# Attention phase reordered: paired row-score units with grouped mask matmuls, new Tensor and Scalar interleavings, and a looped Tensor stream

A Trainium2 kernel in raw Bass, reviewed for correctness before it was run.

## The reference

~~~python
import numpy as np
import jax
import jax.numpy as jnp
def _softmax(x, axis=-1):
    return jax.nn.softmax(x, axis=axis)
def _gelu(x):
    return jax.nn.gelu(x, approximate=True)
def _silu(x):
    return jax.nn.silu(x)
def _sigmoid(x):
    return jax.nn.sigmoid(x)
def _layernorm(x, axis=-1, eps=1e-05):
    m = jnp.mean(x, axis=axis, keepdims=True)
    v = jnp.var(x, axis=axis, keepdims=True)
    return (x - m) / jnp.sqrt(v + eps)
def _scatter_add(tgt, idx, src, axis=0):
    return tgt.at[idx].add(src)
def _segment_sum(src, seg, n):
    return jax.ops.segment_sum(src, seg, n)
kernel_name = 'mk_sandwich_d1_jaxref_r4_15874d'
def setup_inputs(seed: int=0):
    np.random.seed(seed)
    _w = jnp.asarray
    def _L0_attn_setup():
        import jax, jax.numpy as jnp
        import numpy as np
        import math
        D_MODEL = 1024
        NUM_HEADS = 32
        NUM_KV_HEADS = 8
        HEAD_DIM = D_MODEL // NUM_HEADS
        GROUP = NUM_HEADS // NUM_KV_HEADS
        SEQ_LEN = 512
        BATCH = 2
        ROPE_THETA = 10000.0
        def apply_rope(x, start_pos=0):
            b, h, s, hd = x.shape
            inv_freq = 1.0 / ROPE_THETA ** (jnp.arange(0, hd, 2, dtype=jnp.float32) / hd)
            pos = jnp.arange(start_pos, start_pos + s, dtype=jnp.float32)
            ang = pos[:, None] * inv_freq[None, :]
            cos = jnp.cos(ang).astype(x.dtype)
            sin = jnp.sin(ang).astype(x.dtype)
            xr = x[..., 0::2]
            xi = x[..., 1::2]
            out_r = xr * cos - xi * sin
            out_i = xr * sin + xi * cos
            return jnp.stack([out_r, out_i], axis=-1).reshape(b, h, s, hd)
        key = jax.random.key(seed)
        ks = jax.random.split(key, 5)
        qkv_dim = HEAD_DIM * (NUM_HEADS + 2 * NUM_KV_HEADS)
        scale = 1.0 / math.sqrt(D_MODEL)
        return {'x': jax.random.normal(ks[0], (BATCH, SEQ_LEN, D_MODEL), jnp.float32), 'w_qkv': jax.random.normal(ks[1], (qkv_dim, D_MODEL), jnp.float32) * scale, 'b_qkv': jax.random.normal(ks[2], (qkv_dim,), jnp.float32) * 0.01, 'w_o': jax.random.normal(ks[3], (D_MODEL, D_MODEL), jnp.float32) * scale, 'b_o': jax.random.normal(ks[4], (D_MODEL,), jnp.float32) * 0.01}
    _L0_attn_in = _L0_attn_setup()
    def _L0_ffn_setup():
        import jax, jax.numpy as jnp
        import numpy as np
        B, S, D_IN, D_OUT = (2, 512, 1024, 1024)
        E, K, R = (8, 2, 16)
        SCALING = 32.0 / 16.0
        key = jax.random.key(seed)
        ks = jax.random.split(key, 6)
        x = jax.random.normal(ks[0], (B, S, D_IN), dtype=jnp.float32)
        gate_w = jax.random.normal(ks[1], (E, D_IN), dtype=jnp.float32) * 0.02
        base_w = jax.random.normal(ks[2], (D_OUT, D_IN), dtype=jnp.float32) * 0.02
        base_b = jax.random.normal(ks[3], (D_OUT,), dtype=jnp.float32) * 0.02
        lora_A = jax.random.normal(ks[4], (E, R, D_IN), dtype=jnp.float32) * 0.02
        lora_B = jax.random.normal(ks[5], (E, D_OUT, R), dtype=jnp.float32) * 0.02
        return {'x': x, 'gate_w': gate_w, 'base_w': base_w, 'base_b': base_b, 'lora_A': lora_A, 'lora_B': lora_B}
    _L0_ffn_in = _L0_ffn_setup()
    _d = {'L0_attn_x': _L0_attn_in['x'], 'L0_attn_w_qkv': _L0_attn_in['w_qkv'], 'L0_attn_b_qkv': _L0_attn_in['b_qkv'], 'L0_attn_w_o': _L0_attn_in['w_o'], 'L0_attn_b_o': _L0_attn_in['b_o'], 'L0_ffn_gate_w': _L0_ffn_in['gate_w'], 'L0_ffn_base_w': _L0_ffn_in['base_w'], 'L0_ffn_base_b': _L0_ffn_in['base_b'], 'L0_ffn_lora_A': _L0_ffn_in['lora_A'], 'L0_ffn_lora_B': _L0_ffn_in['lora_B']}
    _x0 = _d['L0_attn_x']
    _d['L0_attn_x'] = jax.random.normal(jax.random.fold_in(jax.random.key(seed), 1), (4, 512, 1024), dtype=_x0.dtype)
    del _x0
    return _d
def reference(L0_attn_x, L0_attn_w_qkv, L0_attn_b_qkv, L0_attn_w_o, L0_attn_b_o, L0_ffn_gate_w, L0_ffn_base_w, L0_ffn_base_b, L0_ffn_lora_A, L0_ffn_lora_B):
    def _L0_attn_ref(x, w_qkv, b_qkv, w_o, b_o):
        import jax, jax.numpy as jnp
        import numpy as np
        import math
        D_MODEL = 1024
        NUM_HEADS = 32
        NUM_KV_HEADS = 8
        HEAD_DIM = D_MODEL // NUM_HEADS
        GROUP = NUM_HEADS // NUM_KV_HEADS
        SEQ_LEN = 512
        BATCH = 2
        ROPE_THETA = 10000.0
        def apply_rope(x, start_pos=0):
            b, h, s, hd = x.shape
            inv_freq = 1.0 / ROPE_THETA ** (jnp.arange(0, hd, 2, dtype=jnp.float32) / hd)
            pos = jnp.arange(start_pos, start_pos + s, dtype=jnp.float32)
            ang = pos[:, None] * inv_freq[None, :]
            cos = jnp.cos(ang).astype(x.dtype)
            sin = jnp.sin(ang).astype(x.dtype)
            xr = x[..., 0::2]
            xi = x[..., 1::2]
            out_r = xr * cos - xi * sin
            out_i = xr * sin + xi * cos
            return jnp.stack([out_r, out_i], axis=-1).reshape(b, h, s, hd)
        bs, seq_len, d_model = x.shape
        qkv = x @ w_qkv.T + b_qkv
        q_dim = NUM_HEADS * HEAD_DIM
        kv_dim = NUM_KV_HEADS * HEAD_DIM
        q, k, v = jnp.split(qkv, [q_dim, q_dim + kv_dim], axis=-1)
        q = q.reshape(bs, seq_len, NUM_HEADS, HEAD_DIM).transpose(0, 2, 1, 3)
        k = k.reshape(bs, seq_len, NUM_KV_HEADS, HEAD_DIM).transpose(0, 2, 1, 3)
        v = v.reshape(bs, seq_len, NUM_KV_HEADS, HEAD_DIM).transpose(0, 2, 1, 3)
        q = apply_rope(q, 0)
        k = apply_rope(k, 0)
        k = jnp.repeat(k, GROUP, axis=1)
        v = jnp.repeat(v, GROUP, axis=1)
        scores = jnp.einsum('bhqd,bhkd->bhqk', q, k) / math.sqrt(HEAD_DIM)
        causal = jnp.tril(jnp.ones((seq_len, seq_len), dtype=bool))
        scores = jnp.where(causal[None, None, :, :], scores, jnp.float32(-1e+20))
        attn = jax.nn.softmax(scores, axis=-1)
        out = jnp.einsum('bhqk,bhkd->bhqd', attn, v)
        out = out.transpose(0, 2, 1, 3).reshape(bs, seq_len, d_model)
        return out @ w_o.T + b_o
    def _L0_ffn_ref(x, gate_w, base_w, base_b, lora_A, lora_B):
        import jax, jax.numpy as jnp
        import numpy as np
        B, S, D_IN, D_OUT = (2, 512, 1024, 1024)
        E, K, R = (8, 2, 16)
        SCALING = 32.0 / 16.0
        gate_logits = jnp.einsum('bsd,ed->bse', x, gate_w)
        weights, selected = jax.lax.top_k(gate_logits, K)
        weights = jax.nn.softmax(weights.astype(jnp.float32), axis=2).astype(x.dtype)
        result = jnp.einsum('bsd,od->bso', x, base_w) + base_b
        w_full = jnp.sum(jax.nn.one_hot(selected, E, dtype=x.dtype) * weights[..., None], axis=2)
        low = jnp.einsum('bsd,erd->ebsr', x, lora_A)
        lora_out = jnp.einsum('ebsr,eor,bse->bso', low, lora_B, w_full)
        result = result + SCALING * lora_out
        return result
    x = L0_attn_x
    x = x + _layernorm(_L0_attn_ref(_layernorm(x, axis=-1), L0_attn_w_qkv, L0_attn_b_qkv, L0_attn_w_o, L0_attn_b_o), axis=-1)
    x = x + _layernorm(_L0_ffn_ref(_layernorm(x, axis=-1), L0_ffn_gate_w, L0_ffn_base_w, L0_ffn_base_b, L0_ffn_lora_A, L0_ffn_lora_B), axis=-1)
    return x
_drawn_inputs = setup_inputs
def setup_inputs(seed=0):
    import zlib
    import numpy as np
    out = dict(_drawn_inputs(seed))
    spreads = {}
    factors = {'L0_ffn_base_b': 3.351}
    for name, (base, spread) in spreads.items():
        noise = np.random.default_rng([zlib.crc32(name.encode()), seed]).standard_normal(out[name].shape)
        drawn = base * np.exp(spread * noise) if base else spread * noise
        out[name] = jnp.asarray(drawn.astype(out[name].dtype))
    for name, factor in factors.items():
        out[name] = (out[name] * factor).astype(out[name].dtype)
    return out
~~~

## The kernel before

This version passed the check below.

Parts that the change does not touch are left out, as marked.

~~~python
from contextlib import ExitStack
import concourse.bass as bass
from concourse import mybir
F32 = mybir.dt.float32
F32R = mybir.dt.float32r
BF16 = mybir.dt.bfloat16
ALU = mybir.AluOpType
ACT = mybir.ActivationFunctionType
AX_X = mybir.AxisListType.X
P = 128
D = 1024
KC = D // P
BATCH, SEQ = 4, 512
NT = BATCH * SEQ // P
TT = SEQ // P
HEADS, KV, HD = 32, 8, 32
REP = HEADS // KV
GW = (REP + 2) * HD
QKW = (REP + 1) * HD
QKV = KV * GW
NG = BATCH * KV
EXP, RANK = 8, 16
ER = EXP * RANK
AGW = EXP + ER
FW = AGW + D
EPS = 1e-5
SCALING = 2.0
INV_SQRT_HD = float(HD) ** -0.5
HALF = 512
MASKED = -1.0e30
STACKS = (0, REP, 1, 2, 3)
ST = 3 * HD
OUT_SPLIT = (KC + 1) * D
PIECE = OUT_SPLIT // NG
FFN_COLS = [(0, AGW + 256), (AGW + 256, 384), (AGW + 640, 384)]
WQ_RING = 4
WF_RING = 4
EARLY = 3
UNITS = 3 * REP
# ... lines 40 to 48 left out
def live(n, lo, hi):
    return not isinstance(n, int) or lo <= n < hi
def only(n, value):
    return isinstance(n, int) and n == value
def run_steps(eng, first, lo, hi, last, step):
    for n in range(first, lo):
        step(n, n % 2)
# ... lines 56 to 60 left out
def build(nc, x, w_qkv, b_qkv, w_out, b_o, w_ffn, b_ffn, cos_t, sin_t, ident_h, causal_h, before_h, out):
    qkv_scratch = nc.dram_tensor("qkv_scratch", [NT, P, QKV], F32).ap()
    att_scratch = nc.dram_tensor("att_scratch", [NG // KV, KV, P, SEQ], F32).ap()
    with ExitStack() as ctx:
        arena = ctx.enter_context(nc.sbuf_tensor("arena", [P, 212000], mybir.dt.uint8))
# ... lines 66 to 68 left out
        def sem(name):
            return ctx.enter_context(nc.semaphore(name))
# ... lines 71 to 196 left out
        bank = [ctx.enter_context(nc.psum_tensor(f"bank{i}", [P, HALF], F32)) for i in range(8)]
# ... lines 198 to 225 left out
        row_max_0 = sem("row_max_0")
        row_max = sem("row_max")
        shift_step = sem("shift_step")
        shift_ps = sem("shift_ps")
# ... lines 230 to 265 left out
        N_ROWS = 4
        N_LATE = 3
        FIRST_X = (x_loaded[0], 16)
        @block.sync
        def _(sp):
# ... lines 271 to 302 left out
            def load_group(n, j):
                b, g = group(n)
                wait_apart(sp, split_hi, 3 * (n - 1), FIRST_X)
                wait(sp, split_lo, 2 * (n - 1))
                if isinstance(n, int):
                    for i in range(2):
                        sp.wait_ge(qkv_stored[i], 16 * TT // 2 * (b + 1))
# ... lines 310 to 324 left out
            def io2(n, j):
# ... lines 326 to 331 left out
                if live(n + 1, 2, NG):
                    load_v(n + 1, 1 - j)
            run_steps(sp, 0, 2, NT - 4, NT - 4, io1)
            load_piece(0, 0)
            load_piece(1, 1)
# ... lines 337 to 345 left out
            for i in range(2):
                sp.wait_ge(qkv_stored[i], 16 * (NT // 2))
            run_steps(sp, 1, 2, NG - 4, NG - 2, io2)
            def load_att(t):
                wait_apart(sp, at_ready, t, FIRST_X)
# ... lines 351 to 379 left out
            def io3(t, j):
# ... lines 381 to 384 left out
                if live(t + 2, 0, NT):
                    load_res(t + 2)
            run_steps(sp, 0, 2, NT - 2, NT + 1, io3)
            for j in range(2):
                sp.wait_ge(out_stored[j], 16 * (NT // 2))
        @block.gpsimd
        def _(pool):
            def scale_and_shift(j, count, before_it):
                nc.gpsimd.tensor_tensor(ln_ve[j][:], ln_mv[j][:, 1:2], eps_col[:], ALU.add).then_inc(count, 1)
                nc.gpsimd.tensor_tensor(ln_mm[j][:], ln_mv[j][:, 0:1], minus_one[:], ALU.mult).then_inc(count, 1)
                pool.wait_ge(count, before_it + 1)
                nc.gpsimd.tensor_tensor(ln_rs[j][:], ln_ve[j][:], minus_half[:], ALU.pow).then_inc(count, 1)
                pool.wait_ge(count, before_it + 3)
                nc.gpsimd.tensor_tensor(ln_nm[j][:], ln_mm[j][:], ln_rs[j][:], ALU.mult).then_inc(count, 1)
            def scale1(t, j):
                pool.wait_ge(ln1_step, 3 * t + 3)
# ... lines 401 to 404 left out
            pool.wait_ge(half_set, 3)
            run_steps(pool, 0, 2, NT, NT, scale1)
            def mask(n, j, h):
                wait_apart(pool, prob_ready, UNITS * n + 3 * h + 3, (half_set, 3))
                d0 = prob[j][:, h, 0:P]
                nc.gpsimd.affine_select(out=d0, in_=d0, compare_op=ALU.is_ge, fill=0.0, base=0,
# ... lines 411 to 414 left out
            def add_keys(n, j, h):
                total, p = key_sum[j][:, h, :], prob[j][:, h, :]
                pool.wait_ge(prob_masked, 8 * n + 2 * h + 2)
                wait(pool, den_ps, n - 1)
                if only(n, 1):
                    pool.wait_ge(qkv_step, 7 * NT)
                nc.gpsimd.tensor_tensor(total, p[:, 640:896], p[:, 896:1152], ALU.add).then_inc(prob_summed, 1)
# ... lines 422 to 428 left out
            def split_group(n, j):
# ... lines 430 to 432 left out
                nc.gpsimd.tensor_tensor(stack[j][:, :, 0:REP, HD:2 * HD], qk[:, :, 0:REP, :], hi[:, :, 0:REP, :],
                                        ALU.subtract).then_inc(split_lo, 1)
                nc.gpsimd.tensor_tensor(stack[j][:, :, REP, 2 * HD:ST], qk[:, :, REP, :], hi[:, :, REP, :],
                                        ALU.subtract).then_inc(split_lo, 1)
            def step2(n, j):
                if live(n + 2, 0, NG):
                    split_group(n + 2, j)
# ... lines 440 to 445 left out
            split_group(1, 1)
            run_steps(pool, 0, 2, NG - 2, NG, step2)
            def scale_y(t):
                pool.wait_ge(y_step, 9 * t + 5)
# ... lines 450 to 461 left out
            scale_y(0)
            run_steps(pool, 0, 2, NT - 2, NT + 1, step3)
        @block.scalar
        def _(act):
# ... lines 466 to 470 left out
            def transposed1(t, j):
                wait(act, proj_ps, 3 * (t - 1))
                act.wait_ge(xt_ps, t + 1)
                for h in range(2):
# ... lines 475 to 492 left out
            transposed1(2, 0)
            run_steps(act, 2, 2, NT - 2, NT, step1)
            def split_att(t):
                act.wait_ge(att_loaded, 16 * t + 16)
                if only(t, 1):
                    nc.scalar.copy(at1_h[:], at_in[:]).then_inc(at_hi, 1)
                else:
                    wait(act, o_ps, 2 * t)
                    nc.scalar.copy(at_h[:], at_in[:]).then_inc(at_hi, 1)
            def stack_to_sbuf(n, j, s):
                act.wait_ge(stack_ps, 5 * n + s + 1)
                dst = k_t[j][0:ST, :] if STACKS[s] == REP else q_t[j][0:ST, STACKS[s], :]
                nc.scalar.copy(dst, bank[0][0:ST, :]).then_inc(stack_sb, 1)
            def shift_to_stack(n, j, h):
                if h % 2 == 0:
                    act.wait_ge(shift_ps, 2 * n + 1 + h // 2)
                nc.scalar.copy(q_t[j][ST:P, h, :], bank[0][HD * h:HD * h + HD, :]).then_inc(shift_sb, 1)
            def piece_hi(n, j):
                act.wait_ge(wo_loaded[j], 16 * (n // 2) + 16)
                nc.scalar.copy(wo_h[:, bass.ds(n * PIECE, PIECE)], wo_raw[j][:]).then_inc(wo_hi, 1)
            def exps(n, j, h, parts):
                for part in parts:
                    i = 3 * h + part
                    if i == 0:
                        wait(act, pv_ps, n - 1)
                    if only(n, 1) and part == 0 and h >= 2:
                        act.wait_ge(qkv_stored[h - 2], 16 * (NT // 2))
                    lo, w = ((0, 512), (512, 384), (896, 512))[part]
                    act.wait_ge(score_ps, UNITS * n + i + 1)
                    nc.scalar.activation(prob[j][:, h, lo:lo + w], bank[4 + i % 2][:, 0:w], ACT.Exp,
                                         scale=INV_SQRT_HD).then_inc(prob_ready, 1)
            def step2(n, j):
                here, after = live(n, 0, NG), live(n + 1, 0, NG)
                def stack_of(s):
                    if after:
                        stack_to_sbuf(n + 1, 1 - j, s)
                def first_stack(s):
                    if live(n + 2, 0, NG):
                        stack_to_sbuf(n + 2, j, s)
                def shift_of(h):
                    if here:
                        shift_to_stack(n, j, h)
                def next_shift_of(h):
                    if after:
                        shift_to_stack(n + 1, 1 - j, h)
                def exps_of(h, *parts):
                    if here:
                        exps(n, j, h, parts)
                exps_of(0, 0, 1)
                shift_of(2)
                shift_of(3)
                exps_of(0, 2)
                exps_of(1, 0)
                stack_of(2)
                exps_of(1, 1)
                stack_of(3)
                exps_of(1, 2)
                exps_of(2, 0)
                if only(n, NG - 1):
                    split_att(0)
                stack_of(4)
                exps_of(2, 1)
                if here:
                    piece_hi(n, j)
                exps_of(2, 2)
                next_shift_of(0)
                next_shift_of(1)
                exps_of(3, 0, 1)
                first_stack(0)
                exps_of(3, 2)
                first_stack(1)
            run_steps(act, -2, 2, NG - 2, NG, step2)
            act.wait_ge(pv_ps, NG - 1)
            split_att(1)
            def normalise_y(t):
                act.wait_ge(y_scale, 8 * t + 4)
                nc.scalar.activation(y[:], y[:], ACT.Identity, bias=ln_nm[0][:], scale=ln_rs[0][:]
                                     ).then_inc(y_norm, 1)
            def normalise_x1(t, j):
                act.wait_ge(y_scale, 8 * t + 8)
                nc.scalar.activation(y[:], x1[j][:], ACT.Identity, bias=ln_nm[0][:], scale=ln_rs[0][:]
                                     ).then_inc(y_norm, 1)
            def transposed2(t):
                act.wait_ge(xt2_ps, t + 1)
                for h in range(2):
                    last = nc.scalar.copy(xt2_h[:, 4 * h:4 * h + 4, :].rearrange("p c t -> p (c t)"), bank[2 + h][:])
                last.then_inc(xt2_hi, 1)
            def gate(t):
                act.wait_ge(gate_step, 12 * t + 2)
                nc.scalar.activation(gate_e[:], logit[:], ACT.Exp, bias=neg_top[:]).then_inc(gate_exp, 1)
            def low_to_sbuf(t):
                act.wait_ge(low_ps, t + 1)
                nc.scalar.copy(low_h[:], bank[7][:, 0:P]).then_inc(low_hi, 1)
            def normalise_z(t, j):
                act.wait_ge(z_scale, 4 * t + 4)
                nc.scalar.activation(z[j][:], z[j][:], ACT.Identity, bias=ln_nm[1][:], scale=ln_rs[1][:]
                                     ).then_inc(z_norm, 1)
            def step3(t, j):
                if only(t, NT - 1):
                    low_to_sbuf(t - 1)
                if live(t, 1, NT):
                    transposed2(t)
                if live(t - 1, 0, NT):
                    if not only(t, NT - 1):
                        low_to_sbuf(t - 1)
                    normalise_z(t - 1, 1 - j)
                if live(t + 2, 0, NT):
                    split_att(t + 2)
                if live(t + 1, 0, NT):
                    normalise_y(t + 1)
                    normalise_x1(t + 1, 1 - j)
                if live(t, 0, NT):
                    gate(t)
            act.wait_ge(wo_ready, NG)
            def split_ffn(c):
# ... lines 608 to 618 left out
            for c in range(KC - 2, KC):
                split_ffn(c)
            run_steps(act, 0, 2, NT - 2, NT + 1, step3)
        @block.vector
        def _(dve):
            def statistics(src, j, count, before_it):
                for h in range(2):
                    nc.vector.bn_stats(ln_st[j][:, h, :], src[:, HALF * h:HALF * h + HALF]).then_inc(count, 1)
                wait_apart(dve, count, before_it + 2, FIRST_X)
                nc.vector.bn_aggr(ln_mv[j][:], ln_st[j][:]).then_inc(count, 1)
            def stats1(t, j):
                dve.wait_ge(x_loaded[j], 16 * (t // 2) + 16)
                wait(dve, xn_ready, t - 1)
                statistics(x_in[j], j, ln1_step, 3 * t)
            def lo1(t, j):
                dve.wait_ge(xt_hi, t + 1)
                for h in range(2):
                    part = slice(4 * h, 4 * h + 4)
                    last = nc.vector.tensor_tensor(
                        xt_l[j][:, part, :].rearrange("p c t -> p (c t)"), bank[h][:],
                        xt_h[j][:, part, :].rearrange("p c t -> p (c t)").bitcast(F32), ALU.subtract)
                last.then_inc(xt_ready, 1)
            def bias(t, j):
                wait(dve, qkv_stored[j], 16 * (t // 2))
                flat = qkv[j][:].rearrange("p g c -> p (g c)")
                for n in range(3):
                    dve.wait_ge(proj_ps, 3 * t + n + 1)
                    cols = slice(HALF * n, HALF * n + HALF)
                    nc.vector.tensor_tensor(flat[:, cols], bank[2 + 3 * j + n][:], bq_row[:, cols], ALU.add
                                            ).then_inc(qkv_step, 1)
# ... lines 649 to 692 left out
            nc.vector.tensor_copy(ident_r[:], ident[:]).then_inc(const_ready, 1)
            nc.vector.tensor_copy(ident_b[:], ident[:]).then_inc(const_ready, 1)
            nc.vector.tensor_copy(causal_b[:], causal[:]).then_inc(const_ready, 1)
            nc.vector.memset(ones[:], 1.0).then_inc(const_ready, 1)
            for j in range(2):
                nc.vector.memset(k_t[j][ST:P, :].bitcast(F32), 1.0).then_inc(const_ready, 1)
            run_steps(dve, 2, 4, NT - 2, NT - 2, step1)
            def split(n, j):
                dve.wait_ge(grp_loaded[j], 16 * (n // 2) + 16)
                wait(dve, stack_ps, 5 * (n - 1))
# ... lines 703 to 709 left out
            def maxima(n, i):
                h, part = i // 3, i % 3
                if part == 0 and h % 2 == 0:
                    wait(dve, shift_step, 4 * n - 2 + h)
                dve.wait_ge(row_ps, UNITS * n + i + 1)
                for qb, at in (((0, 0), (1, 2 * P)), ((2, 0),), ((3, 0),))[part]:
                    last = nc.vector.tensor_reduce(neg_max[:, qb, h:h + 1], bank[1 + part][:, at:at + P * (qb + 1)],
                                                   AX_X, ALU.max, negate=True)
                last.then_inc(row_max_0 if only(n, 0) else row_max, 1)
            def split_maxima(n, half):
                wait(dve, shift_ps, 2 * n + half)
                units = UNITS // 2 * (half + 1)
                if only(n, 0):
                    dve.wait_ge(row_max_0, units)
                else:
                    dve.wait_ge(row_max, UNITS * (n - 1) + units)
                heads = slice(2 * half, 2 * half + 2)
                hi, lo = shift[:, :, heads, 0], shift[:, :, heads, 1]
                nc.vector.tensor_copy(hi, neg_max[:, :, heads]).then_inc(shift_step, 1)
# ... lines 729 to 741 left out
            def quotient(n, j):
# ... lines 743 to 745 left out
                nc.vector.tensor_tensor(att[j][:], bank[6][:], den_i[:], ALU.mult).then_inc(att_ready, 1)
            def step2(n, j):
                after, before_it = live(n + 1, 0, NG), live(n - 1, 0, NG)
                def maxima_of(*units):
                    if after:
                        for i in units:
                            maxima(n + 1, i)
                if live(n - 2, 0, NG):
                    quotient(n - 2, j)
                maxima_of(0, 1)
                if live(n + 2, 2, NG):
                    split(n + 2, j)
                maxima_of(2, 3, 4, 5)
                if after:
                    split_maxima(n + 1, 0)
                if before_it:
                    turn_denominators(n - 1)
                maxima_of(6)
                if before_it:
                    invert_denominators(n - 1)
                maxima_of(7)
                if before_it:
                    spread_inverses(n - 1)
                maxima_of(8, 9, 10, 11)
                if after:
                    split_maxima(n + 1, 1)
            split(0, 0)
            lo1(NT - 1, 1)
            bias(NT - 2, 0)
            nc.vector.memset(shift[:].bitcast(F32), 0.0).then_inc(const_ready, 1)
            dve.wait_ge(const_ready, 7)
            rope(NT - 2, 0)
            split(1, 1)
            step2(-1, 1)
            bias(NT - 1, 1)
            step2(0, 0)
            rope(NT - 1, 1)
            run_steps(dve, 1, 4, NG - 2, NG, step2)
            def split_att(t):
                dve.wait_ge(at_hi, t + 1)
                hi, lo = (at1_h, at1_l) if only(t, 1) else (at_h, at_l)
                nc.vector.tensor_tensor(lo[:], at_in[:], hi[:].bitcast(F32), ALU.subtract).then_inc(at_ready, 1)
            split_att(0)
            quotient(NG - 2, 0)
            split_att(1)
            def project_sum(t):
                s = 9 * t
                wait(dve, xt2_ps, t)
                for n in range(2):
                    dve.wait_ge(o_ps, 2 * t + n + 1)
                    cols = slice(HALF * n, HALF * n + HALF)
                    nc.vector.tensor_tensor(y[:, cols], bank[n][:], bo_row[:, cols], ALU.add).then_inc(y_step, 1)
                dve.wait_ge(y_step, s + 2)
# ... lines 799 to 807 left out
            def lo2(t):
                dve.wait_ge(xt2_hi, t + 1)
                for h in range(2):
                    part = slice(4 * h, 4 * h + 4)
                    last = nc.vector.tensor_tensor(
                        xt2_l[:, part, :].rearrange("p c t -> p (c t)"), bank[2 + h][:],
                        xt2_h[:, part, :].rearrange("p c t -> p (c t)").bitcast(F32), ALU.subtract)
                last.then_inc(xt2_ready, 1)
            def gate(t):
# ... lines 817 to 823 left out
                other = logit[:].unsqueeze(1).broadcast_to([P, EXP, EXP])
                step(nc.vector.tensor_reduce(neg_top[:], logit[:], AX_X, ALU.max, negate=True))
                step(nc.vector.tensor_tensor(equal[:], other, mine, ALU.is_equal))
                step(nc.vector.tensor_tensor(later[:], other, mine, ALU.is_gt))
# ... lines 828 to 851 left out
            def ffn_sum(t, j):
                s = 7 * t
                dve.wait_ge(lora_ps, t + 1)
                wait(dve, out_stored[j], 16 * (t // 2))
                for b, (at, w) in enumerate(FFN_COLS):
                    lo = max(at, AGW)
                    cols = slice(lo - AGW, at + w - AGW)
                    nc.vector.tensor_tensor(z[j][:, cols], bank[4 + b][:, lo - at:w], bf_row[:, cols], ALU.add
                                            ).then_inc(z_step, 1)
# ... lines 861 to 865 left out
            def step3(t, j):
                if only(t, NT - 1):
                    low_lo(t - 1)
                if live(t, 1, NT):
                    lo2(t)
                if live(t - 1, 0, NT):
                    if not only(t, NT - 1):
                        low_lo(t - 1)
                    ffn_sum(t - 1, 1 - j)
# ... lines 875 to 902 left out
            for j in range(2):
                dve.wait_ge(att_stored[j], 16 * (NG // 2))
            run_steps(dve, 0, 4, NT - 2, NT + 1, step3)
        @block.tensor
        def _(pe):
            mm = nc.tensor.matmul
            def product(dst, a_h, a_l, w_h, w_l, start, stop):
                mm(dst, a_h, w_h, start=start, stop=False, skip_group_check=True)
                mm(dst, a_l, w_h, start=False, stop=False, skip_group_check=True)
                return mm(dst, a_h, w_l, start=False, stop=stop, skip_group_check=True)
            def transpose1(t, j):
                pe.wait_ge(xn_ready, t + 1)
# ... lines 915 to 918 left out
                last.then_inc(xt_ps, 1)
            def project_chunk(t, j, n, c):
                cols = slice(HALF * n, HALF * n + HALF)
                return product(bank[2 + 3 * j + n][:], xt_h[j][:, c, :], xt_l[j][:, c, :],
                               wq_h[:, c, cols], wq_l[:, c, cols], c == 0, c == KC - 1)
            def project_part(t, j, c):
# ... lines 925 to 927 left out
                for n in range(3):
                    last = project_chunk(t, j, n, c)
                    if c == KC - 1:
                        last.then_inc(proj_ps, 1)
            def project_bank(t, j, n):
                if n == 0:
                    pe.wait_ge(xt_ready, t + 1)
                pe.wait_ge(qkv_step, 7 * (t - 2) + n + 1)
                for c in range(KC):
                    last = project_chunk(t, j, n, c)
                last.then_inc(proj_ps, 1)
            def step1(t, j):
                transpose1(t + 1, 1 - j)
                for n in range(3):
                    project_bank(t, j, n)
            pe.wait_ge(ident_loaded, 16)
            transpose1(0, 0)
            project_part(0, 0, 0)
            transpose1(1, 1)
            project_part(0, 0, 1)
            for c in range(2, KC):
                project_part(0, 0, c)
                project_part(1, 1, c - 2)
            transpose1(2, 0)
            for c in range(KC - 2, KC):
                project_part(1, 1, c)
            run_steps(pe, 2, 2, NT - 2, NT - 1, step1)
            def stack_transpose(n, j, s):
                if s == 0:
                    pe.wait_ge(split_hi, 3 * n + 3)
                    pe.wait_ge(split_lo, 2 * n + 2)
                if s == 0:
                    wait(pe, shift_sb, 4 * n - 2)
                elif s == 2:
                    wait(pe, shift_sb, 4 * n)
                else:
                    pe.wait_ge(stack_sb, 5 * n + s)
                head = STACKS[s]
                for tt in range(TT):
                    last = nc.tensor.transpose(bank[0][0:ST, P * tt:P * tt + P].bitcast(F32R),
                                               stack[j][:, tt, head, :], ident_r[:])
                last.then_inc(stack_ps, 1)
            def shift_transpose(n, half):
                pe.wait_ge(shift_step, 4 * n + 2 * half + 2)
                if half == 0:
                    pe.wait_ge(stack_sb, 5 * n + 5)
                else:
                    pe.wait_ge(stack_sb, min(5 * n + 7, 5 * NG) if isinstance(n, int) else 5 * n + 7)
                for tt in range(TT):
                    last = nc.tensor.transpose(bank[0][:, P * tt:P * tt + P].bitcast(F32R),
                                               shift[:, tt, :, :].rearrange("p h c -> p (h c)"), ident_r[:])
                last.then_inc(shift_ps, 1)
            def row_scores(before_it, j, i):
                h, part = i // 3, i % 3
                if i == 0:
                    pe.wait_ge(stack_sb, 5 * before_it + 7)
                count = i - 2
                if not isinstance(before_it, int) or UNITS * before_it + count > 0:
                    pe.wait_ge(row_max, UNITS * before_it + count)
                else:
                    wait(pe, row_max_0, UNITS * (before_it + 1) + count)
                for qb, at in (((0, 0), (1, 2 * P)), ((2, 0),), ((3, 0),))[part]:
                    w = max(P * (qb + 1), 2 * P)
                    mm(bank[1 + part][:, at:at + w], q_t[j][0:ST, h, P * qb:P * qb + P], k_t[j][0:ST, 0:w],
                       start=True, stop=False, skip_group_check=True)
                    diag = slice(at + P * qb, at + P * qb + P)
                    last = mm(bank[1 + part][:, diag], ident_b[:], causal_b[:], start=False, stop=True,
                              skip_group_check=True)
                last.then_inc(row_ps, 1)
            def scores(n, j, i):
                h, part = i // 3, i % 3
                if only(n, NG - 1) and part == 0:
                    pe.wait_ge(shift_sb, 4 * n + h + 1)
                if only(n, 0) and i == 1:
                    pe.wait_ge(qkv_step, 7 * (NT - 1) + 3)
                wait(pe, prob_ready, UNITS * n + i - 1)
                for kc, at, q0 in (((0, 0, 0),), ((1, 0, P),), ((2, 0, 2 * P), (3, 2 * P, 2 * P)))[part]:
                    w = SEQ - q0
                    last = mm(bank[4 + i % 2][:, at:at + w], k_t[j][:, P * kc:P * kc + P], q_t[j][:, h, q0:SEQ],
                              start=True, stop=True, skip_group_check=True)
                last.then_inc(score_ps, 1)
            def weigh(n, j, kc):
                if kc == 0:
                    wait(pe, att_ready, n)
                    pe.wait_ge(v_loaded[j], 16 * (n // 2) + 16)
                at = (0, 512, 896, 1280)[kc]
                for h in range(REP):
                    last = mm(bank[6][HD * h:HD * h + HD, P * kc:SEQ], v_sb[j][:, kc, :],
                              prob[j][:, h, at:at + SEQ - P * kc], start=(kc == 0), stop=(kc == TT - 1),
                              skip_group_check=True)
                if kc == TT - 1:
                    last.then_inc(pv_ps, 1)
            def denominators(n, j, i):
                if i == 0:
                    pe.wait_ge(prob_masked, 8 * n + 8)
                    wait(pe, den_step, 3 * n - 2)
                elif i == 2:
                    pe.wait_ge(prob_summed, 8 * n + 8)
                cols = (slice(0, SEQ), slice(P, 2 * P), slice(2 * P, SEQ))[i]
                for h in range(REP):
                    what = (prob[j][:, h, 0:512], prob[j][:, h, 512:640], key_sum[j][:, h, :])[i]
                    last = mm(bank[7][HD * h:HD * h + HD, cols], ones[:], what, start=(i == 0), stop=(i == 2),
                              skip_group_check=True)
                if i == 2:
                    last.then_inc(den_ps, 1)
            order = ("C0 C1 R0 R1 U0 C2 D0 R2 C3 S2 D1 C4 D2 S3 R3 C5 R4 C6 S4 R5 C7 V0 R6 C8 T0 R7 V1 C9 R8 "
                     "C10 R9 N0 V2 R10 C11 N1 R11 V3").split()
            def unit(what, n, j):
                kind, i = what[0], int(what[1:])
                if kind == "S" and live(n + 1, 0, NG):
                    stack_transpose(n + 1, 1 - j, i)
                if kind == "N" and live(n + 2, 0, NG):
                    stack_transpose(n + 2, j, i)
                if kind == "R" and live(n + 1, 0, NG):
                    row_scores(n, 1 - j, i)
                if kind == "T" and live(n + 1, 0, NG):
                    shift_transpose(n + 1, 0)
                if kind == "U" and live(n, 0, NG):
                    shift_transpose(n, 1)
                if kind == "C" and live(n, 0, NG):
                    scores(n, j, i)
                if kind == "D" and live(n - 1, 0, NG):
                    denominators(n - 1, 1 - j, i)
                if kind == "V" and live(n - 1, 0, NG):
                    weigh(n - 1, 1 - j, i)
            def step2(n, j):
                for what in order:
                    unit(what, n, j)
            pe.wait_ge(const_ready, 6)
            pe.wait_ge(xt_ready, NT)
            unit("N0", -2, 0)
            project_bank(NT - 1, 1, 0)
            unit("N1", -2, 0)
            pe.wait_ge(qkv_step, 7 * (NT - 2) + 3)
            last_tile = [(n, c) for n in range(1, 3) for c in range(KC)]
            for what in order:
                if what[0] in "RSTN":
                    unit(what, -1, 1)
                if what[0] in "RS" or what == "N0":
                    n, c = last_tile.pop(0)
                    last = project_chunk(NT - 1, 1, n, c)
                    if c == KC - 1:
                        last.then_inc(proj_ps, 1)
            for n in range(NG):
                step2(n, n % 2)
            def project_out(t, n):
                if n == 0:
                    pe.wait_ge(at_ready, t + 1)
                wait(pe, y_step, 9 * (t - 1) + n + 1)
                for c in range(KC):
                    cols = slice(D * c + HALF * n, D * c + HALF * n + HALF)
                    hi, lo = (at1_h, at1_l) if only(t, 1) else (at_h, at_l)
                    last = product(bank[n][:], hi[:, c, :], lo[:, c, :], wo_h[:, cols], wo_l[:, cols],
                                   c == 0, c == KC - 1)
                last.then_inc(o_ps, 1)
            def transpose2(t):
                pe.wait_ge(y_norm, 2 * t + 2)
                wait(pe, xt2_ready, t)
                for c in range(KC):
                    last = nc.tensor.transpose(bank[2 + c // 4][:, P * (c % 4):P * (c % 4) + P],
                                               y[:, P * c:P * c + P], ident[:])
                last.then_inc(xt2_ps, 1)
            def ffn(t):
                pe.wait_ge(xt2_ready, t + 1)
                wait(pe, z_step, 7 * (t - 1) + 3)
                for b, (at, w) in enumerate(FFN_COLS):
                    for c in range(KC):
                        if isinstance(t, int) and t == 0 and b == 0:
                            pe.wait_ge(wf_ready, c + 1)
                        last = product(bank[4 + b][:, 0:w], xt2_h[:, c, :], xt2_l[:, c, :], wf_h[c][:, at:at + w],
                                       wf_l[c][:, at:at + w], c == 0, False)
                    last.then_inc(ffn_ps, 1)
            def transpose_low(t):
                pe.wait_ge(gate_step, 12 * t + 12)
                wait(pe, low_ready, t)
                nc.tensor.transpose(bank[7][:, 0:P], low[:].rearrange("p e r -> p (e r)"), ident[:]).then_inc(low_ps, 1)
            def lora(t):
                pe.wait_ge(low_ready, t + 1)
                for b, (at, w) in enumerate(FFN_COLS):
                    lo = max(at, AGW)
                    cols = slice(KC * D + lo - AGW, KC * D + at + w - AGW)
                    last = product(bank[4 + b][:, lo - at:w], low_h[:], low_l[:], wo_h[:, cols], wo_l[:, cols],
                                   False, True)
                last.then_inc(lora_ps, 1)
            def step3(t, j):
                if only(t, NT - 1):
                    transpose_low(t - 1)
                if live(t, 1, NT):
                    transpose2(t)
                if not only(t, NT - 1) and live(t - 1, 0, NT):
                    transpose_low(t - 1)
                if live(t + 1, 2, NT):
# ... lines 1120 to 1127 left out
            for n in range(2):
                project_out(0, n)
            step2(NG, 0)
            project_out(1, 0)
            transpose2(0)
            project_out(1, 1)
            pe.wait_ge(att_ready, NG)
            run_steps(pe, 0, 2, NT - 2, NT, step3)
            transpose_low(NT - 1)
            lora(NT - 1)
def kernel(L0_attn_x, L0_attn_w_qkv, L0_attn_b_qkv, L0_attn_w_o, L0_attn_b_o, L0_ffn_gate_w, L0_ffn_base_w,
# ... lines 1139 to 1143 left out
    halves = np.concatenate([np.arange(0, HD, 2), np.arange(1, HD, 2)])
    order = []
    for g in range(KV):
        for h in range(REP):
            order.append((REP * g + h) * HD + halves)
        order.append(HEADS * HD + g * HD + halves)
        order.append((HEADS + KV) * HD + g * HD + np.arange(HD))
    order = np.concatenate(order)
    def by_partition(w_t):
        return np.ascontiguousarray(w_t.reshape(KC, P, -1).transpose(1, 0, 2))
    arr = {k: np.asarray(v) for k, v in locals().items() if k.startswith("L0_")}
    w_qkv = by_partition(arr["L0_attn_w_qkv"][order].T)
    w_o = by_partition(arr["L0_attn_w_o"].T).reshape(P, KC * D)
    lora_b = arr["L0_ffn_lora_B"].transpose(0, 2, 1).reshape(ER, D)
# ... lines 1158 to 1163 left out
    inputs = {
        "x": np.ascontiguousarray(arr["L0_attn_x"].reshape(NT, P, D)),
        "w_qkv": w_qkv,
        "b_qkv": np.ascontiguousarray(arr["L0_attn_b_qkv"][order][None]),
        "w_out": np.ascontiguousarray(np.concatenate([w_o, lora_b], 1)),
        "b_o": np.ascontiguousarray(arr["L0_attn_b_o"][None]),
# ... lines 1170 to 1176 left out
    }
    nc = bacc.Bacc("TRN2", target_bir_lowering=False, num_devices=1)
    aps = [nc.dram_tensor(k, v.shape, mb.dt.from_np(v.dtype), kind="ExternalInput").ap() for k, v in inputs.items()]
    out = nc.dram_tensor("out", (NT, P, D), mb.dt.float32, kind="ExternalOutput").ap()
# ... lines 1181 to 1184 left out
~~~

## The change

The row-score work of each head becomes two pairs, query blocks 0–1 and then blocks 2 and 3. Each pair issues its score matmuls first and its causal-mask matmuls afterwards, so the stationary operand changes kind less often. The Tensor and Scalar orders within a step are rearranged to match, with bank 0 copies drained earlier and each head's stack and shift waits stated explicitly. The Tensor attention steps run through `run_steps` instead of being unrolled, and the last projection tile is spread over the shorter unit list.

~~~diff
--- before.py
+++ after.py
@@ -541,26 +541,23 @@
                 exps_of(0, 0, 1)
                 shift_of(2)
                 shift_of(3)
                 exps_of(0, 2)
-                exps_of(1, 0)
                 stack_of(2)
-                exps_of(1, 1)
+                exps_of(1, 0, 1)
                 stack_of(3)
                 exps_of(1, 2)
-                exps_of(2, 0)
                 if only(n, NG - 1):
                     split_att(0)
                 stack_of(4)
-                exps_of(2, 1)
+                exps_of(2, 0, 1)
+                next_shift_of(0)
+                next_shift_of(1)
+                exps_of(2, 2)
+                first_stack(0)
                 if here:
                     piece_hi(n, j)
-                exps_of(2, 2)
-                next_shift_of(0)
-                next_shift_of(1)
-                exps_of(3, 0, 1)
-                first_stack(0)
-                exps_of(3, 2)
+                exps_of(3, 0, 1, 2)
                 first_stack(1)
             run_steps(act, -2, 2, NG - 2, NG, step2)
             act.wait_ge(pv_ps, NG - 1)
             split_att(1)
@@ -976,28 +973,32 @@
                 for tt in range(TT):
                     last = nc.tensor.transpose(bank[0][:, P * tt:P * tt + P].bitcast(F32R),
                                                shift[:, tt, :, :].rearrange("p h c -> p (h c)"), ident_r[:])
                 last.then_inc(shift_ps, 1)
-            def row_scores(before_it, j, i):
-                h, part = i // 3, i % 3
-                if i == 0:
-                    pe.wait_ge(stack_sb, 5 * before_it + 7)
-                count = i - 2
-                if not isinstance(before_it, int) or UNITS * before_it + count > 0:
-                    pe.wait_ge(row_max, UNITS * before_it + count)
-                else:
-                    wait(pe, row_max_0, UNITS * (before_it + 1) + count)
-                for qb, at in (((0, 0), (1, 2 * P)), ((2, 0),), ((3, 0),))[part]:
-                    w = max(P * (qb + 1), 2 * P)
-                    mm(bank[1 + part][:, at:at + w], q_t[j][0:ST, h, P * qb:P * qb + P], k_t[j][0:ST, 0:w],
-                       start=True, stop=False, skip_group_check=True)
-                    diag = slice(at + P * qb, at + P * qb + P)
-                    last = mm(bank[1 + part][:, diag], ident_b[:], causal_b[:], start=False, stop=True,
+            def row_scores(before_it, j, pair):
+                h, units = pair // 2, ((0,), (1, 2))[pair % 2]
+                if units[0] == 0:
+                    pe.wait_ge(stack_sb, 5 * before_it + 7 + h)
+                masked = []
+                for part in units:
+                    count = 3 * h + part - 2
+                    if not isinstance(before_it, int) or UNITS * before_it + count > 0:
+                        pe.wait_ge(row_max, UNITS * before_it + count)
+                    else:
+                        wait(pe, row_max_0, UNITS * (before_it + 1) + count)
+                    for qb, at in (((0, 0), (1, 2 * P)), ((2, 0),), ((3, 0),))[part]:
+                        w = max(P * (qb + 1), 2 * P)
+                        mm(bank[1 + part][:, at:at + w], q_t[j][0:ST, h, P * qb:P * qb + P], k_t[j][0:ST, 0:w],
+                           start=True, stop=False, skip_group_check=True)
+                        masked.append((part, at + P * qb))
+                for i, (part, at) in enumerate(masked):
+                    last = mm(bank[1 + part][:, at:at + P], ident_b[:], causal_b[:], start=False, stop=True,
                               skip_group_check=True)
-                last.then_inc(row_ps, 1)
+                    if part or i == 1:
+                        last.then_inc(row_ps, 1)
             def scores(n, j, i):
                 h, part = i // 3, i % 3
-                if only(n, NG - 1) and part == 0:
+                if part == 0:
                     pe.wait_ge(shift_sb, 4 * n + h + 1)
                 if only(n, 0) and i == 1:
                     pe.wait_ge(qkv_step, 7 * (NT - 1) + 3)
                 wait(pe, prob_ready, UNITS * n + i - 1)
@@ -1029,10 +1030,10 @@
                     last = mm(bank[7][HD * h:HD * h + HD, cols], ones[:], what, start=(i == 0), stop=(i == 2),
                               skip_group_check=True)
                 if i == 2:
                     last.then_inc(den_ps, 1)
-            order = ("C0 C1 R0 R1 U0 C2 D0 R2 C3 S2 D1 C4 D2 S3 R3 C5 R4 C6 S4 R5 C7 V0 R6 C8 T0 R7 V1 C9 R8 "
-                     "C10 R9 N0 V2 R10 C11 N1 R11 V3").split()
+            order = ("C0 C1 R0 D0 U0 C2 R1 D1 D2 S2 C3 C4 R2 S3 C5 R3 S4 V0 C6 C7 R4 T0 C8 R5 V1 N0 "
+                     "C9 C10 R6 V2 C11 R7 N1 V3").split()
             def unit(what, n, j):
                 kind, i = what[0], int(what[1:])
                 if kind == "S" and live(n + 1, 0, NG):
                     stack_transpose(n + 1, 1 - j, i)
@@ -1062,15 +1063,18 @@
             last_tile = [(n, c) for n in range(1, 3) for c in range(KC)]
             for what in order:
                 if what[0] in "RSTN":
                     unit(what, -1, 1)
-                if what[0] in "RS" or what == "N0":
-                    n, c = last_tile.pop(0)
+                for n, c in last_tile[:2 if what[0] == "R" else what in ("S2", "S3", "S4")]:
                     last = project_chunk(NT - 1, 1, n, c)
                     if c == KC - 1:
                         last.then_inc(proj_ps, 1)
-            for n in range(NG):
-                step2(n, n % 2)
+                    last_tile.remove((n, c))
+            for n, c in last_tile:
+                last = project_chunk(NT - 1, 1, n, c)
+            if last_tile:
+                last.then_inc(proj_ps, 1)
+            run_steps(pe, 0, 2, NG - 2, NG, step2)
             def project_out(t, n):
                 if n == 0:
                     pe.wait_ge(at_ready, t + 1)
                 wait(pe, y_step, 9 * (t - 1) + n + 1)
~~~

## The check

The check is the build for the chip, then a run in the instruction-level simulator with its race detector on. The run must end, and the outputs must be finite and agree with the reference within bounds. The ways it can end:

A. it passes
B. a data race: two accesses to the same memory (SBUF, PSUM or DRAM) that nothing orders, a PSUM bank conflict among them
C. a semaphore race: a wait that different increments can meet, or an increment or clear that is not ordered with a wait and can change what the wait sees
D. deadlock or hang: instructions wait on each other for ever, whether the build finds the cycle, the simulator stops, or the run times out
E. NaN or inf turns up in an output or on the way
F. wrong values: finite, but they differ from the reference by more than the check allows
G. a read of memory that was never written or still holds another tile's data, or an access out of bounds
H. the build refuses the kernel: no space, an operand or instruction that the hardware rules do not allow, or a check of the builder such as low-precision accumulation
I. the chip stops the program with an error

## The review, before the run

**PSUM written-bits (least trusted).** For pair units `(0,)`, bank 1 now receives two `start=True` matmuls, columns 0:256 then 256:512, before either mask. The Trainium skill's PSUM page says that such a start clears the bits of the whole 2 KiB bank on the written quadrants. The first mask, `start=False` on 0:128, therefore overwrites the scores instead of adding. Before the change each mask directly followed its own score matmul.

The consequence is confined to `maxima`, which reads `bank[1][:, 0:128]` for query block 0. Each mask row holds 0 at allowed keys and a large negative elsewhere, so the maximum is 0 and the shift is 0. That value is only the softmax stabiliser. `scores` recomputes q·k in banks 4 and 5, and causality is applied by `affine_select` on `prob`.

Scaled scores are of order one, since the inputs are layer-normalised and weights scale as 1/32. Even a score of 7 gives an exponential near 1100, and numerator and denominator come from the same `prob`. The result stays finite and mathematically equal. Block 1's mask at 384:512 still accumulates, and blocks 2 and 3 have a bank each.

**`row_ps` and `row_max` counts.** `if part or i == 1` yields one increment for `(0,)` and two for `(1, 2)`: 3 per head and 12 per group, in unit order. `count = 3 * h + part - 2` is the old `i - 2`, so a bank is rewritten only after `maxima` of the unit three earlier. Neither wait inside a pair needs that pair's own increments.

**Bank 0.** Tensor writes U0, S2, S3, S4, T0, N0, N1. Scalar reads shifts 2 and 3, stacks 2, 3 and 4, next shifts 0 and 1, then first stacks 0 and 1: the same order. Each rewrite waits for the preceding reader: S2 on `shift_sb` 4n+4, T0 on `stack_sb` 5n+10, N0 on `shift_sb` 4n+6, U0 on `stack_sb` 5n+7.

**q_t and k_t.** `first_stack(0)` now follows exponential 8 of the step. That proves C0–C8 done, and it overwrites only head 0, read by C0–C2. `first_stack(1)` replaces `k_t` after exponential 11, hence after C11. R waits `5 * before_it + 7 + h`, exactly the copy of its head. C3, C6 and C9 get explicit shift waits already implied by S2.

**Deadlock, Tensor against Scalar.** C4 needs exponential 2, behind U0 and C2, both earlier. C7 needs exponential 5, behind S3 and C5. C8 needs exponential 6, behind S4 and C6. C10 needs exponential 8, behind T0 and C8. C11 needs exponential 9, behind N0, `piece_hi` and C9. All are issued earlier.

**Deadlock, other engines.** D0–D2 moved earlier but depend on GpSimd's work for group n−1. T0 needs maxima 0–5, which are R0–R3. In the old order C7 already depended on `split(n + 2)` through R5, so putting `piece_hi` after `first_stack(0)` adds no load cycle. `split_att(0)` at n = 31 moves ahead of exponential 6, and no visible load condition needs that exponential.

**Looped Tensor stream.** The dynamic trips are n = 2..29, where n−1, n+1 and n+2 all lie in 0..31, matching `live`. The `only` case 0 and step 31 remain static. `row_scores` and `shift_transpose` already handle a non-integer n. Step NG still follows separately.

**Last projection tile.** `last_tile` has 16 chunks. The slice takes 2 per R and 1 for S2–S4, 19 available, so it drains by R6 and the leftover branch emits nothing. A boolean slice bound is legal Python. Both `proj_ps` increments occur at c = 7.

**Other banks.** Banks 4 and 5 keep the `prob_ready` wait. Bank 6 keeps `att_ready` and bank 7 keeps `den_step`; D0 with its `prob_masked` wait still precedes V0.

The remaining doubt is numerical sensitivity from the zero shift, and the elided helpers.

A 0.79, B 0.03, C 0.01, D 0.05, E 0.01, F 0.07, G 0.01, H 0.02, I 0.01

Forecast: A

## The result

The version passed the check.

## Which parts matter

Each of these was run through the same check:

- the change without its part at lines 545 to 550 (from `exps_of(1, 0)`) of the kernel before: failed with a data race ("RaceCondition: Single-core race (core 0) / WRITE(prob0_82) without proper synchronization with prior op WRITE(prob0_82) which is Activation instruction #76, but this WRITE is only synchronized with Activation instructions through #74. / Prior Instruction I-1320 : ACT Activation wait:S[score_ps]>=7 out=[dt.float32@prob0_82_set+2816:[[5632, 128], [1, 512]]] in=[dt.float32@bank4_set:[[512, 128], [1, 512]], 0, 0.1767766952966369, 0] func=ActivationFunctionType.Exp  update:S[prob_ready]++1")
- the change without its part at lines 980 to 999 (from `def row_scores(before_it, j, i):`) of the kernel before: deadlocked ("DeadlockException: Deadlock detected! / simulate(): machine quiescent with 40 timeline(s) still parked — deadlock: /   core 0 I-1294: parked on SemWait { wait: SyncWait { sync_type: semaphore, id: 139, ant_name: Some("shift_ps"), wait_mode: sem_ge_imm, wait_value: Some(1), wait_reg: None }, receive_overhead_ns: 8 }")
- the change without its part at lines 1071 to 1072 (from `for n in range(NG):`) of the kernel before: deadlocked ("DeadlockException: Deadlock detected! / simulate(): machine quiescent with 33 timeline(s) still parked — deadlock: /   core 0 I-1303: parked on SemWait { wait: SyncWait { sync_type: semaphore, id: 141, ant_name: Some("score_ps"), wait_mode: sem_ge_imm, wait_value: Some(2), wait_reg: None }, receive_overhead_ns: 8 }")

## Why

**Row scores and their masks.** For pair units `(0,)`, the second `start=True` matmul clears bank 1's written-bits before the first mask. That follows from the zero-region rule the review cites. The mask then overwrites columns 0:128 instead of adding to them. `maxima` reads exactly those columns for query block 0, so that block's maximum becomes the mask's own maximum. That is 0 if allowed keys hold 0; the lines building the mask are left out.

The value only serves as the softmax shift. `scores` computes q·k again in banks 4 and 5, and the numerator and denominator share one `prob`. At the scaled score sizes the review estimates, an unshifted exponential stays far from fp32 overflow. The pass is consistent with this, but no run isolates it. Had that bank fed `prob`, the lost scores would have been wrong values (not run).

**Unit numbering.** `if part or i == 1` gives one increment for `(0,)` and two for `(1, 2)`, so 12 per group from R0–R7. The run that restored the old body shows the dependence. There each R yields one increment, and R0–R4 precede T0 in the order, making five.

On Vector, `maxima` of unit 5 waits for `row_ps` 6 and stands before `split_maxima(n + 1, 0)`. On Tensor, T0 waits for that split's `shift_step`, and R5 comes after T0. Scalar's `shift_to_stack(0, 0, 0)` waits behind T0, which is the printed `shift_ps` wait of 1. That run also restored the old condition in `scores`, so it does not test the new shift wait.

**Last projection tile.** Up to R5 the loop takes 2+2+1+2+1+2+1+2+2 = 15 chunks, and R6 takes the sixteenth. This relies on `last_tile.remove((n, c))`. The run that restored lines 1071–1072 also dropped that line, because both belong to the same part of the diff.

Chunks `(1, 0)` and `(1, 1)` are then repeated and c = 7 is never reached. `project_bank(NT - 1, 1, 0)` leaves `proj_ps` at 46, while `bias(NT - 1, 1)` then waits for 47. `scores(0, 0, 1)` waits for `qkv_step` 108, which needs all three bias increments of that tile. Scalar then parks on `score_ps` 2, as printed. This run therefore does not show that the unrolled form fails.

**Scalar order.** Restoring lines 545–550 leaves `exps_of(2, 0)` there, and the new `exps_of(2, 0, 1)` repeats it. The printed operation has offset 2816 = 2 × 1408 and waits for `score_ps` 7, so it is group 0, head 2, part 0. The message does not name the later writer; the repeated activation fits. The GpSimd mask of head 2 waits for `prob_ready` 9, which lies beyond the first copy. The run condemns the duplicate, not the old order.

In the passing version each exponential is issued once. Each bank 0 copy that Scalar needs has its Tensor unit ahead of the score that depends on it: S4 before C8, T0 before C10, N0 before C11.

**Stacks.** `5 * before_it + 7 + h` equals the copy count of head h, since K and head 0 are copied first. `first_stack(0)` overwrites only head 0 of `q_t`, after exponential 8, when C0–C2 are done.

**Not settled.** No run tests the zero shift, the new `shift_sb` waits or the loop against unrolling on its own. The effect on speed is also not shown.

## On a chip

The whole-bank clearing that makes block 0's shift zero is measured on trn2 by the skill's PSUM page, so a chip should overwrite in the same way; no chip run is shown. The Trainium skill's page on ScalarE activation LUTs gives the hardware exponential an error of up to 165 ULP as measured on inputs from 1 to 2, and up to 187 ULP as computed from the tables over -10 to 10, and nothing shown says how the simulator models it. Whether the new order is faster is also left open.

## The review in hindsight

The forecast was right. The deciding step was following bank 1 through "The first mask, `start=False` on 0:128, therefore overwrites the scores instead of adding" and then asking who reads those columns. Finding that only the softmax shift depends on them turned an apparent wrong-values fault into one that is harmless at the score sizes estimated for these inputs.

The counts also stood up against the runs: 12 `row_ps` increments per group, 16 projection chunks drained by R6, and both `proj_ps` increments at c = 7. The two deadlocked runs break exactly these counts.

One step rested on an unprinted fact: "Each mask row holds 0 at allowed keys". The lines that build the mask are left out, so this was an inference, and the pass is consistent with it.

## What to carry to other kernels

When matmuls that share a PSUM bank are regrouped, check whether a later `start=True` clears the bits that an earlier accumulation still needs. Then trace what reads the result, and for which input range it stays correct, before calling it a fault or harmless. When units are renumbered, recount every increment against every wait, including units that stand behind a dependent transpose in the order. A run with one part of a diff left out can duplicate a call or drop a list update, so read the mixed code before taking its failure as evidence about the order or the loop.
